# A change to a kernel

A Trainium2 kernel in raw Bass. Each change is traced through the code before it is run; then its result is given, and at the end why.

## The inputs

From the reference program:

~~~python
kernel_name = 'mk_gnn_resnorm_d2_gnn_r8_e48da5'
~~~

The reference program's inputs, by name, type and shape:

~~~text
x: float32 [6250, 128]
src: int32 [100000]
dst: int32 [100000]
L0_gnn_t: float32 [1]
L0_gnn_time_w1: float32 [1, 256]
L0_gnn_time_b1: float32 [256]
L0_gnn_time_w2: float32 [256, 256]
L0_gnn_time_b2: float32 [256]
L0_gnn_in_w: float32 [128, 256]
L0_gnn_in_b: float32 [256]
L0_gnn_gcn_w: float32 [4, 256, 256]
L0_gnn_gcn_b: float32 [4, 256]
L0_gnn_res_w1: float32 [4, 256, 256]
L0_gnn_res_b1: float32 [4, 256]
L0_gnn_res_g1: float32 [4, 256]
L0_gnn_res_be1: float32 [4, 256]
L0_gnn_res_w2: float32 [4, 256, 256]
L0_gnn_res_b2: float32 [4, 256]
L0_gnn_res_g2: float32 [4, 256]
L0_gnn_res_be2: float32 [4, 256]
L0_gnn_out_w1: float32 [256, 256]
L0_gnn_out_b1: float32 [256]
L0_gnn_out_w2: float32 [256, 128]
L0_gnn_out_b2: float32 [128]
L1_gnn_W_l: float32 [128, 128]
L1_gnn_W_r: float32 [128, 128]
L1_gnn_b: float32 [128]
L1_gnn_gamma: float32 [128]
L1_gnn_beta: float32 [128]
~~~

## The kernel

This version passes the check below. Parts that the changes do not touch are left out, as marked.

~~~python
from contextlib import ExitStack
import concourse.bass as bass
from concourse import mybir
ALU = mybir.AluOpType
ACT = mybir.ActivationFunctionType
F32 = mybir.dt.float32
F32R = mybir.dt.float32r
BF16 = mybir.dt.bfloat16
F16 = mybir.dt.float16
I32 = mybir.dt.int32
P = 128
GROUP = 8
BATCH = 16
BANKS = 8
BANK = 512
EPS = 1e-5
PAD_DST = 1 << 20
def gnn_kernel(nc: bass.Bass, a: dict, out: bass.AP):
    N, D = a["x"].shape
    E = a["src"].shape[0]
    H = a["L0_gnn_in_w"].shape[1]
    L = a["L0_gnn_gcn_w"].shape[0]
    T = -(-N // P)
    NP = T * P
    KH = H // P
    NG = NP // GROUP
    CODES = T * GROUP
    ROWS = -(-E // P)
    CW = 112
    ROWS_PAD = -(-(ROWS + 1) // CW) * CW
    CK = ROWS_PAD // CW
    PAIRS = -(-(ROWS + NG) // CW) * CW
    PK = PAIRS // CW
# ... lines 34 to 37 left out
    XB = 7
    assert T % XB == 0
    PIECES = T // XB
    TG = P // GROUP
    LAST = N - (T - 1) * P
# ... lines 43 to 49 left out
    feats = scratch("feats", (NP, 2 * H), F32)
# ... lines 51 to 53 left out
    with ctx:
        held, stages = [], []
        def sem(name):
            held.append(nc.alloc_semaphore(f"{name}_{len(stages)}"))
            return held[-1]
# ... lines 59 to 64 left out
        ident = ctx.enter_context(nc.sbuf_tensor("ident", [P, P], F32))
        deg_inv_sqrt = ctx.enter_context(nc.sbuf_tensor("deg_inv_sqrt", [P, T], F32))
        deg_inv = ctx.enter_context(nc.sbuf_tensor("deg_inv", [P, T], F32))
        banks = ctx.enter_context(nc.psum_tensor("banks", [P, BANKS * BANK], F32))
        general = ctx.enter_context(nc.sbuf_tensor("general", [1, 1], I32))
# ... lines 70 to 86 left out
        feat = ctx.enter_context(nc.sbuf_tensor("x1_parts", [P, T, 2 * D], F32R))
# ... lines 88 to 90 left out
def build_counts(nc, a, g):
    (N, E, T, NP, NG, CODES, ROWS, CW, ROWS_PAD, CK, PAIRS, PK, NV, TAIL, GB) = (
        g[k] for k in ("N", "E", "T", "NP", "NG", "CODES", "ROWS", "CW", "ROWS_PAD", "CK", "PAIRS", "PK",
                       "NV", "TAIL", "GB"))
    ident, banks, general = g["ident"], g["banks"], g["general"]
    src_rows, dst_rows, pair_table, in_degree = (g[k] for k in ("src_rows", "dst_rows", "pair_table", "in_degree"))
    counts = g["counts"][0]
    with ExitStack() as ctx:
        def sb(name, shape, dt=F32):
            return ctx.enter_context(nc.sbuf_tensor(name, shape, dt))
        def sem(name):
            return g["sem"](name)
# ... lines 103 to 109 left out
        zeros_bf = sb("zeros_bf", [P, 512], BF16)
# ... lines 111 to 140 left out
        low = sb("low", [P, PAIRS])
        tab = sb("tab", [P, 6, PK])
        tab_c = sb("tab_c", [P, 4, PK], I32)
        spare = sb("spare", [P, PK])
        s_slot = sb("s_slot", [P, PK], I32)
        tab_i = sb("tab_i", [1, 4, PAIRS], I32)
        code_iota = sb("code_iota", [P, max(CODES, P)], F16)
        part = sb("part", [P, 1])
        one_hot = sb("one_hot", [P, BATCH, CODES + 1 + P], BF16)
        block_out = sb("block_out", [P, BATCH, CODES + 1], BF16)
        most = sb("most", [P, PAIRS], BF16)
        dst_next = sb("dst_next", [CW, CK * P + 1], I32)
        falls = sb("falls", [CW, CK * P])
        odd = sb("odd", [P, 2])
        ones_f = sb("ones_f", [P, P])
        s_tail = sem("tail_made")
        s_rows = sem("rows_written")
# ... lines 158 to 171 left out
        s_turn = sem("codes_turned")
        s_copied = sem("codes_copied")
# ... lines 174 to 176 left out
        s_zero = sem("banks_zeroed")
        s_hot = sem("one_hot_ready")
        s_mm = sem("pair_multiplied")
        s_ev = sem("block_copied")
# ... lines 181 to 183 left out
        s_st = [sem(f"block_stored{u}") for u in range(BATCH)]
        block = ctx.enter_context(nc.Block())
        TURN = 4
        def load(eng, ap, most):
            _, v = nc.values_load_multi_w_load_instructions(
                ap, engines=(eng.engine,), min_val=0, max_val=most,
                skip_runtime_bounds_check_because="the tables hold no others")
            return v
        def store_blocks(eng, b, slots):
            at = load(eng, tab_i[0:1, 3, bass.ds(b * BATCH, BATCH)], NG + BATCH - 1)
# ... lines 194 to 231 left out
        def _(pool):
# ... lines 233 to 242 left out
            for k in range(PK):
                for dst, table in ((dst_e, dst_rows), (src_e, src_rows)):
                    nc.gpsimd.indirect_dma_start(dst[:, k, :], None, table,
                                                 bass.IndirectOffsetOnAxis(row_i[0:CW, k:k + 1], 0)).then_inc(s_edges, 16)
            pool.wait_ge(s_group_in, 16)
            with pool.Fori(0, PAIRS // BATCH) as b:
                store_blocks(pool, b, [u for u in range(BATCH // 2) if u % 3 == 2])
                check_blocks(pool, b, 0)
                store_blocks(pool, b, [u for u in range(BATCH // 2, BATCH) if u % 3 == 2])
                check_blocks(pool, b, 1)
        @block.vector
        def _(dve):
# ... lines 255 to 257 left out
                ins.then_inc(s_v, 1)
                dve.wait_ge(s_v, n[0])
            v = nc.vector
            v.memset(ones_bf[:], 1.0)
            v.memset(ones_f[:], 1.0)
            v.memset(odd[:], 0.0)
            v.memset(one_hot[:, :, CODES:CODES + 1], 1.0)
            v.memset(ones_row[:], 1.0)
            link(v.memset(zeros_bf[:], 0.0))
            dve.wait_ge(s_iota, 6)
            link(v.tensor_scalar(ident[:], group_iota[:, 0:P], part[:, 0:1], None, ALU.is_equal))
            dve.wait_ge(s_ends, 32)
            link(v.tensor_copy(ends[:].rearrange("q j k -> q (j k)"), ends_i[:].rearrange("q j k o -> q (j k o)")))
            for j in range(2 * CK):
                e = ends[:].rearrange("q j k -> q (j k)")[:, j:j + 1]
                last = v.tensor_scalar(below[:, j, :], bounds[0:CW, :], e, None, ALU.is_gt)
            last.then_inc(s_below, 1)
# ... lines 275 to 277 left out
            link(v.tensor_tensor(n_pairs[:], end_row[:, 1:NV], first_row[:, 0:NG], ALU.subtract))
            link(v.tensor_scalar(n_pairs[:], n_pairs[:], 1.0, None, ALU.max))
            v.tensor_tensor_scan(pair_end[:], ones_row[:], n_pairs[:], 0.0, ALU.mult, ALU.add)
            link(v.tensor_tensor(shift[:], first_row[:, 1:NV], first_row[:, 0:NG], ALU.subtract))
            link(v.tensor_tensor(shift[:], shift[:], n_pairs[:], ALU.subtract))
# ... lines 283 to 337 left out
            v.tensor_copy(deg_g[:].rearrange("q b d -> q (b d)"), banks[0:CW, 0:GB * GROUP]).then_inc(s_deg_g, 1)
            for j in range(2 * -(-PK // TURN)):
                k0 = (j // 2) * TURN
# ... lines 341 to 346 stand in the diff
                for u in range(BATCH):
                    if not first:
                        dve.wait_ge(s_mm, b + u - BATCH + 1)
                    v.tensor_scalar(one_hot[:, u, 0:CODES], code_iota[:, 0:CODES], code[:, bass.ds(b + u, 1)], None, ALU.is_equal)
                    v.tensor_scalar(one_hot[:, u, CODES + 1:], code_iota[:, 0:P], low[:, bass.ds(b + u, 1)], None,
                                    ALU.is_equal).then_inc(s_hot, 1)
            turn(0, True)
            with dve.Fori(1, PAIRS // BATCH) as b:
                turn(b, False)
            dve.wait_ge(s_checked, 2 * (PAIRS // BATCH))
            link(v.tensor_reduce(odd[:, 1:2], most[:], mybir.AxisListType.X, ALU.max))
# ... lines 358 to 363 left out
        def _(act):
            act.wait_ge(s_group_in, 16)
            act.wait_ge(s_zero, 1)
            def turn(b_no, first):
                b = b_no * BATCH
                at = load(act, tab_i[0:1, 1, bass.ds(b, BATCH)], (BANKS - 1) * BANK)
                for u in range(BATCH):
                    if not first or u:
                        act.wait_ge(s_mm, b + u)
                    if not first:
                        act.wait_ge(s_st[u], b_no * 16)
                        if u % (BATCH // 2) == 0:
                            act.wait_ge(s_checked, 2 * b_no - 1 + u // (BATCH // 2))
                    nc.scalar.activation(block_out[:, u, :], banks[:, bass.ds(at[u], CODES + 1)], ACT.Copy).then_inc(s_ev, 1)
            turn(0, True)
            with act.Fori(1, PAIRS // BATCH) as b:
                turn(b, False)
        @block.tensor
        def _(pe):
            pe.wait_ge(s_v, 1)
            pe.wait_ge(s_below, 1)
            for j in range(2):
                for lo, hi in [(x, min(x + BANK, NV)) for x in range(0, NV, BANK)]:
                    for k in range(CK):
                        last = nc.tensor.matmul(banks[:, 1024 * j + lo:1024 * j + hi], ones_bf[0:CW, :],
                                                below[:, CK * j + k, lo:hi], start=(k == 0), stop=(k == CK - 1))
            last.then_inc(s_count, 1)
            pe.wait_ge(s_hits, 1)
            for k in range(PK):
                pe.wait_ge(s_in_group, k + 1)
                for b in range(GB):
                    last = nc.tensor.matmul(banks[0:CW, b * GROUP:(b + 1) * GROUP], in_group[:, k % 2, b * CW:(b + 1) * CW],
# ... lines 396 to 400 left out
            for j in range(2 * -(-PK // TURN)):
# ... lines 402 to 404 left out
                for k in range(k0, min(k0 + TURN, PK)):
                    at = (1 + j % 4) * BANK + (k - k0) * CW
                    last = nc.tensor.transpose(banks[:, at:at + CW], (m_f, r_f)[j % 2][:, k, :], ident[0:CW, 0:CW])
                last.then_inc(s_turn, 1)
            pe.wait_ge(s_deg_g, 1)
            pe.wait_ge(s_copied, 2 * -(-PK // TURN))
            for i in range(BANKS):
                last = nc.tensor.matmul(banks[:, i * BANK:(i + 1) * BANK], zeros_bf[:, 0:P], zeros_bf[:], start=True, stop=True)
            last.then_inc(s_zero, 1)
            pe.wait_ge(s_group_in, 16)
            def turn(b_no, first):
                b = b_no * BATCH
                at = load(pe, tab_i[0:1, 0, bass.ds(b, BATCH)], (BANKS - 1) * BANK)
                after = load(pe, tab_i[0:1, 2, bass.ds(b, BATCH)], (BANKS - 1) * BANK)
                for u in range(BATCH):
                    pe.wait_ge(s_hot, b + u + 1)
                    if not first or u >= 6:
                        pe.wait_ge(s_ev, b + u - 5)
                    nc.tensor.matmul(banks[:, bass.ds(after[u], 2)], zeros_bf[:, 0:P], zeros_bf[:, 0:2], start=True, stop=True, skip_group_check=True)
                    nc.tensor.matmul(banks[:, bass.ds(at[u], CODES + 1)], one_hot[:, u, CODES + 1:], one_hot[:, u, 0:CODES + 1],
                                     start=False, stop=True, skip_group_check=True).then_inc(s_mm, 1)
            turn(0, True)
            with pe.Fori(1, PAIRS // BATCH) as b:
                turn(b, False)
            pe.wait_ge(s_odd, 1)
            pe.wait_ge(s_ev, PAIRS)
            nc.tensor.matmul(banks[:, 0:1], ones_f[:], odd[:, 1:2], start=True, stop=True).then_inc(s_odd, 1)
def build_general(nc, a, g):
    T, NG, CODES, ROWS_PAD, banks, general = (g[k] for k in ("T", "NG", "CODES", "ROWS_PAD", "banks", "general"))
    src_rows, dst_rows, in_degree, counts, end_stage = (g[k] for k in ("src_rows", "dst_rows", "in_degree", "counts", "end_stage"))
    with ExitStack() as ctx:
        def sb(name, shape, dt=F32):
            return ctx.enter_context(nc.sbuf_tensor("b_" + name, shape, dt))
        sem = g["sem"]
        R = ROWS_PAD
# ... lines 440 to 443 left out
        code_iota = sb("code_iota", [P, max(CODES, P)], F16)
        one_hot = sb("one_hot", [P, CODES + P], BF16)
        high, low = sb("high", [P, CODES], BF16), sb("low", [P, CODES], BF16)
# ... lines 447 to 477 left out
        with nc.Fori(0, NG) as group:
            s_v, s_hot, s_mm = sem("vector_step"), sem("one_hot_ready"), sem("edges_multiplied")
            s_node, s_high, s_low = sem("nodes_summed"), sem("high_made"), sem("low_made")
            s_deg, s_out, s_deg_out = sem("degree_summed"), sem("counts_stored"), sem("degree_stored")
            with nc.Block() as block:
                @block.vector
                def _(dve):
# ... lines 485 to 494 left out
                    link(v.tensor_scalar(code[:], code[:], 1.0, None, ALU.subtract))
                    link(v.tensor_scalar(rel[:], rel[:], float(GROUP), None, ALU.subtract))
                    with dve.Fori(0, R) as j:
                        dve.wait_ge(s_mm, j + 1)
                        v.tensor_scalar(one_hot[:, 0:CODES], code_iota[:, 0:CODES], code[:, bass.ds(j, 1)], None, ALU.is_equal)
                        v.tensor_scalar(one_hot[:, CODES:], code_iota[:, 0:P], r_f[:, bass.ds(j, 1)], None, ALU.is_equal).then_inc(s_hot, 1)
                    dve.wait_ge(s_mm, R + 1)
                    v.tensor_reduce(node_sum[:], banks[:, 0:CODES].rearrange("r (s d) -> r d s", d=GROUP), mybir.AxisListType.X,
                                    ALU.add).then_inc(s_node, 1)
                    dve.wait_ge(s_high, 1)
                    v.tensor_tensor(low[:], banks[:, 0:CODES], high[:], ALU.subtract).then_inc(s_low, 1)
                    dve.wait_ge(s_deg, 1)
                    v.tensor_copy(degree[:], banks[0:GROUP, BANK:BANK + 1]).then_inc(s_deg, 1)
                @block.scalar
                def _(act):
                    act.wait_ge(s_mm, R + 1)
                    nc.scalar.activation(high[:], banks[:, 0:CODES], ACT.Copy).then_inc(s_high, 1)
                @block.tensor
                def _(pe):
                    nc.tensor.matmul(banks[:, 0:BANK], zeros[:, 0:P], zeros[:, P:], start=True, stop=True, skip_group_check=True).then_inc(s_mm, 1)
                    with pe.Fori(0, R) as j:
                        pe.wait_ge(s_hot, j + 1)
                        nc.tensor.matmul(banks[:, 0:CODES], one_hot[:, CODES:], one_hot[:, 0:CODES], start=False, stop=True,
                                         skip_group_check=True).then_inc(s_mm, 1)
                    pe.wait_ge(s_node, 1)
                    nc.tensor.matmul(banks[0:GROUP, BANK:BANK + 1], node_sum[:], ones[:], start=True, stop=True).then_inc(s_deg, 1)
                @block.sync
                def _(sp):
                    for to, part, made in zip(counts, (high, low), (s_high, s_low)):
                        sp.wait_ge(made, 1)
                        sp.dma_start(to[bass.ds(group, 1)].rearrange("g r c -> r (g c)"), part[:]).then_inc(s_out, 16)
# ... lines 526 to 534 left out
    return bass.AP(tensor=ap.tensor, offset=ap.offset, ap=[[0, P]] + [list(x) for x in ap.ap])
def start_features(nc, a, g):
    T, N, D, H, KH, LAST, ident, banks, dis, deg_inv, in_degree, feats, h_rows = (
        g[k] for k in ("T", "N", "D", "H", "KH", "LAST", "ident", "banks", "deg_inv_sqrt", "deg_inv", "in_degree", "feats", "h_rows"))
    with ExitStack() as ctx:
        def sb(name, shape, dt=F32):
            return ctx.enter_context(nc.sbuf_tensor("i_" + name, shape, dt))
        def sem(name):
            return g["sem"](name)
        U = 7
# ... lines 545 to 547 left out
        time_w2 = sb("time_w2", [P, KH, H])
        b2_row = sb("b2_row", [P, H])
        inb_row = sb("inb_row", [P, H])
        in_w = sb("in_w", [P, H])
# ... lines 552 to 562 stand in the diff
        half = sb("half", [P, T])
        s_deg_in = sem("i_degrees_loaded")
        s_deg_tr = sem("i_degrees_turned")
        s_deg1 = sem("i_degrees_with_loops")
        s_half = sem("i_half_made")
        s_root = sem("i_roots_made")
        s_w = sem("i_weights")
        s_hid = sem("i_hidden")
# ... lines 571 to 577 stand in the diff
        s_mm = sem("i_multiplied")
        s_h = sem("i_h")
# ... lines 580 to 586 stand in the diff
        f_v = feats.rearrange("(t p) f -> p t f", p=P)
        h_v = h_rows.rearrange("(t p) f -> p t f", p=P)
        @block.sync
        def _(sp):
            sp.dma_start(deg_t[:], in_degree.rearrange("(t p) -> t p", p=P)).then_inc(s_deg_in, 16)
            col = lambda v: v.rearrange("(k p) -> p k", p=P)
            with nc.allow_non_contiguous_dma(reason="small columns"):
                sp.dma_start(t_col[:], broadcast_row(a["L0_gnn_t"])).then_inc(s_w, 16)
                sp.dma_start(w1_col[:], col(a["L0_gnn_time_w1"].rearrange("o f -> (o f)"))).then_inc(s_w, 16)
                sp.dma_start(b1_col[:], col(a["L0_gnn_time_b1"])).then_inc(s_w, 16)
            sp.dma_start(time_w2[:], a["L0_gnn_time_w2"].rearrange("(k p) f -> p k f", p=P)).then_inc(s_w, 16)
# ... lines 598 to 621 stand in the diff
            for k in range(KH):
# ... lines 623 to 638 stand in the diff
            nc.tensor.transpose(banks[:, 0:T], deg_t[:], ident[0:T, 0:T]).then_inc(s_deg_tr, 1)
            pe.wait_ge(s_wide, 1)
# ... lines 641 to 658 stand in the diff
            dve.wait_ge(s_deg_tr, 1)
            v.tensor_scalar(deg[:], banks[:, 0:T], 1.0, None, ALU.max)
            v.tensor_scalar(deg1[:], banks[:, 0:T], 1.0, None, ALU.add).then_inc(s_deg1, 1)
            dve.wait_ge(s_deg1, 1)
            v.reciprocal(deg_inv[:], deg[:])
            dve.wait_ge(s_hid, 1)
            for k in range(KH):
                ins = v.tensor_copy(hidden_wide[:, k, :], hidden[:, k:k + 1].to_broadcast([P, P]))
            ins.then_inc(s_wide, 1)
            dve.wait_ge(s_w, 16 * 7)
            v.tensor_tensor(c_row[:], b2_row[:], inb_row[:], ALU.add).then_inc(s_c, 1)
            dve.wait_ge(s_c, 1)
# ... lines 671 to 691 stand in the diff
            pool.wait_ge(s_half, 1)
            pool.wait_ge(s_deg1, 1)
            nc.gpsimd.tensor_tensor(dis[:], deg1[:], half[:], ALU.pow).then_inc(s_root, 1)
class Counts:
    def __init__(self, nc, ctx, g, name, planes):
        self.nc, self.g, self.planes = nc, g, planes
        T, self.PIECES, self.XB, self.TG, CODES = g["T"], g["PIECES"], g["XB"], g["TG"], g["CODES"]
        self.T = T
        self.packed = ctx.enter_context(nc.sbuf_tensor(f"{name}{planes}_" + "packed", [P, 2, self.TG, CODES], BF16))
        self.wide = ctx.enter_context(nc.sbuf_tensor(f"{name}{planes}_" + "wide", [P, self.PIECES, self.XB, P], F32R))
        self.loaded = [g["sem"](f"{name}_loaded{p}") for p in range(2)]
        self.made = [g["sem"](f"{name}_made{q}") for q in range(self.PIECES)]
        self.used = [g["sem"](f"{name}_used{q}") for q in range(self.PIECES)]
    def of_slot(self, r, m, p):
        return r * ((self.T + 1 - p) // 2) + m + 1
# ... lines 707 to 710 left out
    def piece_done(self, r, m, p, k=None):
        k = self.planes - 1 if k is None else k
        return (r * self.T + 2 * m + p) * self.planes + k + 1 + self.planes
    def load(self, sp, r, m, p, first):
        for k in range(self.planes):
            for q in range(self.PIECES):
                if self.planes == 2:
                    sp.wait_ge(self.made[q], self.piece_done(r, m, p, k) - 2)
                else:
                    sp.wait_ge(self.made[q], self.piece_done(r, 0, -1) if first else self.piece_done(r, m - 1, p))
            slot = k if self.planes == 2 else p
            sp.dma_start(self.packed[:, slot], self.g["counts"][k][bass.ds((2 * m + p) * self.TG, self.TG)].rearrange("g r c -> r g c")
                         ).then_inc(self.loaded[slot], 16)
    def convert(self, eng, copy, r, m, p, q, k=0):
# ... lines 725 to 727 left out
        elif q in (0, 1):
# ... lines 729 to 734 left out
def gcn_layers(nc, a, g, planes):
    T, N, H, KH, L, PIECES, XB, ident, banks, dis, feats, h_rows = (
        g[k] for k in ("T", "N", "H", "KH", "L", "PIECES", "XB", "ident", "banks", "deg_inv_sqrt", "feats", "h_rows"))
    assert T % 2 == 1 and KH == 2
    with ExitStack() as ctx:
        def sb(name, shape, dt=F32):
            return ctx.enter_context(nc.sbuf_tensor(f"g{planes}_" + name, shape, dt))
        def sem(name):
            return g["sem"]("g_" + name)
        cnt = Counts(nc, ctx, g, "c", planes)
        feat = sb("feat", [P, T, 2 * H], F32R)
        w_raw = sb("w_raw", [P, 3, KH, H])
        w = sb("w", [P, 3, KH, 2, H], F32R)
        rows = sb("rows", [P, 5, H])
# ... lines 749 to 755 left out
        h_b = sb("h_b", [P, H])
        h1 = sb("h1", [P, H])
# ... lines 758 to 769 left out
        parts = sb("parts", [P, 2, 2 * H], F32R)
        s_feat = [sem(f"feat_loaded{q}") for q in range(PIECES)]
        s_w = sem("weights_loaded")
        s_wh, s_wl = sem("weights_high"), sem("weights_low")
        s_const = sem("consts_made")
        s_hin = [sem(f"h_loaded{p}") for p in range(2)]
        s_st = [sem(f"tile_stored{p}") for p in range(2)]
        names = ("agg low z turn1 zh zl gcn hb h1 turn2 hh hl h1be res1 u1 st1 mv1 ve1 rs1 n1 turn3 r rh rl "
                 "res2 u2 st2 mv2 ve2 rs2 n2 m2 h2 y ph pl").split()
        S = {x: sem("s_" + x) for x in names}
        block = ctx.enter_context(nc.Block())
        bank = lambda i, w_: banks[:, i * BANK:i * BANK + w_]
        A0, B_T1, B_G, B_T2, B_R1, B_T3, B_R2 = 0, 2, 3, 4, 5, 6, 7
        GCN_B, B1, B2, G2, BE2 = range(5)
        done, before = cnt.done, cnt.before
        DVE_PIECES = (1, 3, 5)
        W_NAMES = ("L0_gnn_gcn_w", "L0_gnn_res_w1", "L0_gnn_res_w2")
        R_NAMES = ("L0_gnn_gcn_b", "L0_gnn_res_b1", "L0_gnn_res_b2", "L0_gnn_res_g2", "L0_gnn_res_be2")
        LOADS = len(W_NAMES) + len(R_NAMES) + 2
        def credit(eng, sems, n=1):
            for s in sems:
                eng.sem_inc(s, n)
        def layer(eng, l, body, before_tiles=None):
            if before_tiles:
                before_tiles(l)
            M = T // 2
            body(l, (0, 0), None, None)
            body(l, (0, 1), (0, 0), None)
            with eng.Fori(1, M) as m:
                body(l, (m, 0), (m - 1, 1), (m - 1, 0))
                body(l, (m, 1), (m, 0), (m - 1, 1))
            body(l, (M, 0), (M - 1, 1), (M - 1, 0))
            body(l, None, (M, 0), (M - 1, 1))
            body(l, None, None, (M, 0))
        def nxt(tile):
            m, p = tile
            if isinstance(m, int) and 2 * m + p == T - 1:
                return None
            return (m, 1) if p == 0 else (m + 1, 0)
        def early(tile):
# ... lines 810 to 845 stand in the diff
                    sp.dma_start(h_rows[bass.ds((2 * m + p) * P, P), :], h2[:, p]).then_inc(s_st[p], 16)
# ... lines 847 to 854 stand in the diff
        def _(pe):
            credit(pe, cnt.used, planes)
            credit(pe, [S[x] for x in "agg turn1 gcn turn2 res1 turn3 res2".split()])
            pe.wait_ge(s_const, 1)
            def turn(to, src, s, l, t, needs):
                for x in needs:
                    pe.wait_ge(S[x], done(l, *t))
                for k in range(KH):
                    ins = nc.tensor.transpose(banks[:, to * BANK + k * P:to * BANK + (k + 1) * P], src[:, k * P:(k + 1) * P], ident[:])
                ins.then_inc(S[s], 1)
# ... lines 865 to 874 left out
            def body(l, t, d1, d2):
# ... lines 876 to 922 left out
        def _(act):
# ... lines 924 to 929 left out
            def wait(x, l, t):
                act.wait_ge(S[x], done(l, *t))
# ... lines 932 to 940 left out
            def body(l, t, d1, d2):
# ... lines 942 to 945 left out
                if d1 is not None:
                    act.wait_ge(s_const, 1)
                    wait("agg", l, d1)
                    s.activation(low_sum[:], banks[:, d1[1] * BANK + H:(d1[1] + 1) * BANK], ACT.Copy,
                                 scale=dis[:, bass.ds(2 * d1[0] + d1[1], 1)]).then_inc(S["low"], 1)
# ... lines 951 to 980 left out
        def _(dve):
# ... lines 982 to 989 left out
            def wait(l, t, *xs):
                for x in xs:
                    dve.wait_ge(S[x], done(l, *t))
            def start(l):
# ... lines 994 to 996 left out
                for j in range(3):
                    ins = v.tensor_tensor(w[:, j, :, 1, :], w_raw[:, j], w[:, j, :, 0, :].bitcast(F32), ALU.subtract)
                ins.then_inc(s_wl, 1)
            def body(l, t, d1, d2):
                n = nxt(t) if t is not None else None
                for q in DVE_PIECES:
                    if planes == 2:
                        conv(l, t, q, 1)
                if d1 is not None:
                    wait(l, d1, "low")
                    v.scalar_tensor_tensor(out=z[:], in0=bank(d1[1], H), scalar=dis[:, bass.ds(2 * d1[0] + d1[1], 1)],
                                           in1=low_sum[:], op0=ALU.mult, op1=ALU.add).then_inc(S["z"], 1)
                if d2 is not None:
                    wait(l, d2, "rh")
                    v.tensor_tensor(r_l[:], r_act[:], r_h[:].bitcast(F32), ALU.subtract).then_inc(S["rl"], 1)
                if d1 is not None:
# ... lines 1013 to 1018 stand in the diff
                    wait(l, d2, "u2")
                    v.bn_stats(st2[:], u2[:]).then_inc(S["st2"], 1)
# ... lines 1021 to 1029 stand in the diff
                if d1 is not None:
                    wait(l, d1, "hh")
                    v.tensor_tensor(h1_l[:], bank(B_T2, H), h1_h[:].bitcast(F32), ALU.subtract).then_inc(S["hl"], 1)
                conv(l, n, 3)
                if d2 is not None:
                    m, p = d2
                    wait(l, d2, "m2", "h1be")
                    if not early(d2):
                        dve.wait_ge(s_st[p], 32 * (cnt.of_slot(l, m, p) - 1) + 1)
                    v.tensor_tensor(h2[:, p], m2[:], h1_be[:], ALU.add).then_inc(S["h2"], 1)
                if d1 is not None:
                    wait(l, d1, "res1")
                    v.tensor_tensor(u1[:], bank(B_R1, H), rows[:, B1], ALU.add).then_inc(S["u1"], 1)
                    wait(l, d1, "u1")
# ... lines 1044 to 1058 left out
        def _(pool):
# ... lines 1060 to 1062 left out
            def wait(l, t, *xs):
                for x in xs:
                    pool.wait_ge(S[x], done(l, *t))
# ... lines 1066 to 1073 left out
            def body(l, t, d1, d2):
                if d1 is not None:
                    m, p = d1
                    pool.wait_ge(s_hin[p], 16 * cnt.of_slot(l, m, p))
                    pool.wait_ge(S["h1"], before(l, m, p))
                    gp.tensor_tensor(h_b[:], h_in[:, p], rows[:, GCN_B], ALU.add).then_inc(S["hb"], 1)
                if d2 is not None:
                    root(l, d2, 2, mv2, ve2, rs2)
                    wait(l, d2, "n2")
                    gp.tensor_tensor(m2[:], n2[:], rows[:, G2], ALU.mult).then_inc(S["m2"], 1)
                if d1 is not None:
                    wait(l, d1, "h1")
                    pool.wait_ge(S["h2"], before(l, *d1))
                    gp.tensor_tensor(h1_be[:], h1[:], rows[:, BE2], ALU.add).then_inc(S["h1be"], 1)
                    root(l, d1, 1, mv1, ve1, rs1)
            with pool.Fori(0, L) as l:
                layer(pool, l, body, start)
def output_mlp(nc, a, g):
    T, N, D, H, KH, LAST, ident, banks, h_rows, x1_rows = (
        g[k] for k in ("T", "N", "D", "H", "KH", "LAST", "ident", "banks", "h_rows", "x1_rows"))
    with ExitStack() as ctx:
        def sb(name, shape, dt=F32):
            return ctx.enter_context(nc.sbuf_tensor("o_" + name, shape, dt))
        def sem(name):
            return g["sem"]("o_" + name)
        U = 7
        TURNS = T // U
# ... lines 1101 to 1104 left out
        h_in, x_in = sb("h_in", [P, 2, U, H]), sb("x_in", [P, 2, U, D])
# ... lines 1106 to 1111 left out
        parts = sb("parts", [P, U, 2 * D], F32R)
        s_in = [sem(f"in{p}") for p in range(2)]
        S = {x: sem(x) for x in "w b wh wl const zero turn1 ah al mm1 mid silu turn2 ch cl mm2 xb f st mv ve rs x1 ph pl out".split()}
        block = ctx.enter_context(nc.Block())
        h_v = h_rows.rearrange("(t p) f -> p t f", p=P)
        x_v = a["x"][0:(T - 1) * P, :].rearrange("(t p) d -> p t d", p=P)
# ... lines 1118 to 1145 left out
            def turn(b, src, s):
                for u in range(U):
                    for k in range(KH):
                        ins = nc.tensor.transpose(banks[:, u * BANK + k * P:u * BANK + (k + 1) * P], src[:, u, k * P:(k + 1) * P], ident[:])
                    ins.then_inc(S[s], 1)
# ... lines 1151 to 1244 left out
def sage_layer(nc, a, g, feat, act_h, planes):
    T, D, PIECES, XB, ident, banks, deg_inv, x1_rows = (
        g[k] for k in ("T", "D", "PIECES", "XB", "ident", "banks", "deg_inv", "x1_rows"))
    with ExitStack() as ctx:
        def sb(name, shape, dt=F32):
            return ctx.enter_context(nc.sbuf_tensor(f"s{planes}_" + name, shape, dt))
        def sem(name):
            return g["sem"]("s1_" + name)
        cnt = Counts(nc, ctx, g, "d", planes)
        w_raw = sb("w_raw", [P, 2, D])
# ... lines 1255 to 1261 left out
        s_feat = [sem(f"feat_loaded{q}") for q in range(PIECES)]
        s_w, s_wt, s_wtc, s_wh, s_wl = (sem(x) for x in ("w", "wt", "wtc", "wh", "wl"))
        S = {x: sem(x) for x in "low mean own turn bh bl prod pre relu".split()}
        block = ctx.enter_context(nc.Block())
        done, before = cnt.done, cnt.before
        DVE_PIECES = (1, 3, 5)
        M = T // 2
# ... lines 1269 to 1276 left out
        def nxt(tile):
            m, p = tile
            if isinstance(m, int) and 2 * m + p == T - 1:
                return None
            return (m, 1) if p == 0 else (m + 1, 0)
        def early(t):
            return isinstance(t[0], int) and t[0] == 0
        def credit(eng, sems, n=1):
# ... lines 1285 to 1298 left out
            def body(t, d1):
                n = nxt(t) if t is not None else None
                if n is not None:
                    cnt.load(sp, 0, n[0], n[1], isinstance(n[0], int) and n[0] == 0)
# ... lines 1303 to 1362 left out
            def body(t, d1):
                n = nxt(t) if t is not None else None
                for q in range(PIECES):
                    if planes == 2 and q not in DVE_PIECES:
                        conv(t, q, 1)
                conv(n, 0)
                if d1 is not None:
                    m, p = d1
                    act.wait_ge(s_wtc, 1)
                    act.wait_ge(cnt.used[PIECES - 1], cnt.piece_done(0, m, p))
                    s.activation(low_sum[:], banks[:, p * BANK + D:p * BANK + 2 * D], ACT.Copy,
                                 scale=deg_inv[:, bass.ds(2 * m + p, 1)]).then_inc(S["low"], 1)
                conv(n, 2)
                if d1 is not None:
                    act.wait_ge(S["turn"], done(0, m, p))
                    s.activation(b_h[:], banks[:, 2 * BANK:2 * BANK + 2 * D], ACT.Copy).then_inc(S["bh"], 1)
                conv(n, 4)
                if d1 is not None:
                    act.wait_ge(s_wtc, 1)
                    act.wait_ge(S["pre"], done(0, m, p))
                    s.activation(act_h[:, bass.ds(2 * m + p, 1), :].rearrange("p o f -> p (o f)"), pre[:], ACT.Relu).then_inc(S["relu"], 1)
                conv(n, 6)
# ... lines 1385 to 1400 left out
            def body(t, d1):
                n = nxt(t) if t is not None else None
                for q in DVE_PIECES:
                    if planes == 2:
                        conv(t, q, 1)
                if d1 is not None:
                    m, p = d1
                    dve.wait_ge(S["low"], done(0, m, p))
                    v.scalar_tensor_tensor(out=both[:, 0], in0=banks[:, p * BANK:p * BANK + D], scalar=deg_inv[:, bass.ds(2 * m + p, 1)],
                                           in1=low_sum[:], op0=ALU.mult, op1=ALU.add).then_inc(S["mean"], 1)
                    x = feat[:, bass.ds(2 * m + p, 1), :].rearrange("p o f -> p (o f)").bitcast(F32)
                    v.tensor_tensor(both[:, 1], x[:, 0:D], x[:, D:], ALU.add).then_inc(S["own"], 1)
                conv(n, 1)
                if d1 is not None:
                    dve.wait_ge(S["bh"], done(0, m, p))
                    v.tensor_tensor(b_l[:], banks[:, 2 * BANK:2 * BANK + 2 * D], b_h[:].bitcast(F32), ALU.subtract).then_inc(S["bl"], 1)
                conv(n, 3)
                conv(n, 5)
                if d1 is not None:
                    dve.wait_ge(S["prod"], done(0, m, p))
                    dve.wait_ge(S["relu"], before(0, m, p))
                    v.tensor_tensor(pre[:], banks[:, 3 * BANK:3 * BANK + D], b_row[:], ALU.add).then_inc(S["pre"], 1)
            turns(dve, body)
def batchnorm_out(nc, a, g, feat, act_h):
    T, N, D, LAST, banks, out = (g[k] for k in ("T", "N", "D", "LAST", "banks", "out"))
    with ExitStack() as ctx:
        def sb(name, shape, dt=F32):
            return ctx.enter_context(nc.sbuf_tensor("f_" + name, shape, dt))
        def sem(name):
            return g["sem"]("f_" + name)
        U = 7
# ... lines 1432 to 1438 left out
        mu, var, scale = sb("mu", [P, D]), sb("var", [P, D]), sb("scale", [P, D])
# ... lines 1440 to 1442 left out
        s_in, s_p, s_mask, s_sum, s_v, s_c, s_sq, s_sqm, s_sum2, s_var, s_scale, s_x2, s_fin, s_st, s_mv, s_ve, s_rs, s_y, s_out = (
            sem(x) for x in ("in part mask sum v centred sq sqm sum2 var scale x2 fin st mv ve rs y out".split()))
# ... lines 1445 to 1551 left out
~~~

## The check

Each version is built for the chip and then run in the instruction-level simulator with its race detector on. The run must end, and the outputs must be finite and agree with the reference within bounds. A version can fail by a data race, a semaphore race, a deadlock, NaN or inf, wrong values, a read of memory that it has not written, or a refusal by the build. The simulator fills memory that was never written with NaN and refuses most reads of bytes that still belong to an earlier tile.

## Change 1, to the kernel above

~~~diff
--- before.py
+++ after.py
@@ -341,6 +341,7 @@
                 w = min(TURN, PK - k0) * CW
                 dve.wait_ge(s_turn, j + 1)
                 v.tensor_copy((code, low)[j % 2][:, k0 * CW:k0 * CW + w], banks[:, (1 + j % 4) * BANK:(1 + j % 4) * BANK + w]).then_inc(s_copied, 1)
+            dve.wait_ge(s_copied, 2 * -(-PK // TURN))
             dve.wait_ge(s_group_in, 16)
             def turn(b_no, first):
                 b = b_no * BATCH
@@ -552,11 +553,11 @@
         hidden = sb("hidden", [P, KH])
         hidden_wide = sb("hidden_wide", [P, KH, P])
         c_row = sb("c_row", [P, H])
-        x_in = sb("x_in", [P, U, D])
+        x_in = sb("x_in", [P, 2, U, D])
         x_t = sb("x_t", [P, U, D])
-        h = sb("h", [P, U, H])
+        h = sb("h", [P, 2, U, H])
         y = sb("y", [P, U, H])
-        parts = sb("parts", [P, U, 2 * H], F32R)
+        parts = sb("parts", [P, 2, U, 2 * H], F32R)
         deg_t = sb("deg_t", [T, P])
         deg = sb("deg", [P, T])
         deg1 = sb("deg1", [P, T])
@@ -571,7 +572,7 @@
         s_wide = sem("i_wide")
         s_te = sem("i_time")
         s_c = sem("i_row")
-        s_x = sem("i_x_loaded")
+        s_x = [sem(f"i_x_loaded{p}") for p in range(2)]
         s_zero = sem("i_zeroed")
         s_turn = sem("i_turned")
         s_xt = sem("i_turned_copied")
@@ -580,7 +581,7 @@
         s_y = sem("i_y")
         s_hi = sem("i_high")
         s_lo = sem("i_low")
-        s_st = sem("i_stored")
+        s_st = [sem(f"i_stored{p}") for p in range(2)]
         block = ctx.enter_context(nc.Block())
         TURNS = T // U
         x_v = a["x"][0:(T - 1) * P, :].rearrange("(t p) d -> p t d", p=P)
@@ -598,24 +599,25 @@
             sp.dma_start(b2_row[:], broadcast_row(a["L0_gnn_time_b2"])).then_inc(s_w, 16)
             sp.dma_start(inb_row[:], broadcast_row(a["L0_gnn_in_b"])).then_inc(s_w, 16)
             sp.dma_start(in_w[:], a["L0_gnn_in_w"]).then_inc(s_w, 16)
-            def store(b):
+            def load_x(b):
+                if b < TURNS - 1:
+                    sp.dma_start(x_in[:, b % 2], x_v[:, b * U:(b + 1) * U, :]).then_inc(s_x[b % 2], 16)
+                    return
+                sp.wait_ge(s_zero, 1)
+                sp.dma_start(x_in[:, b % 2, 0:U - 1, :], x_v[:, b * U:T - 1, :]).then_inc(s_x[b % 2], 16)
+                sp.dma_start(x_in[0:LAST, b % 2, U - 1, :], a["x"][(T - 1) * P:N, :]).then_inc(s_x[b % 2], 16)
+            load_x(0)
+            for b in range(TURNS):
+                if b + 1 < TURNS:
+                    if b:
+                        sp.wait_ge(s_turn, U * b)
+                    load_x(b + 1)
                 sp.wait_ge(s_h, U * b + U)
-                sp.dma_start(h_v[:, bass.ds(b * U, U), :], h[:]).then_inc(s_st, 16)
+                sp.dma_start(h_v[:, b * U:(b + 1) * U, :], h[:, b % 2]).then_inc(s_st[b % 2], 16)
                 sp.wait_ge(s_lo, U * b + U)
-                sp.dma_start(f_v[:, bass.ds(b * U, U), :], parts[:].bitcast(F32)).then_inc(s_st, 16)
-            sp.dma_start(x_in[:], x_v[:, 0:U, :]).then_inc(s_x, 16)
-            store(0)
-            with sp.Fori(1, TURNS - 1) as b:
-                sp.wait_ge(s_st, 32 * b)
-                sp.dma_start(x_in[:], x_v[:, bass.ds(b * U, U), :]).then_inc(s_x, 16)
-                store(b)
-            sp.wait_ge(s_st, 32 * (TURNS - 1))
-            sp.dma_start(x_in[:, 0:U - 1, :], x_v[:, (TURNS - 1) * U:T - 1, :]).then_inc(s_x, 16)
-            sp.wait_ge(s_zero, 1)
-            sp.wait_ge(s_x, 16 * TURNS)
-            sp.dma_start(x_in[0:LAST, U - 1, :], a["x"][(T - 1) * P:N, :]).then_inc(s_x, 16)
-            store(TURNS - 1)
-            sp.wait_ge(s_st, 32 * TURNS)
+                sp.dma_start(f_v[:, b * U:(b + 1) * U, :], parts[:, b % 2].bitcast(F32)).then_inc(s_st[b % 2], 16)
+            for p in range(2):
+                sp.wait_ge(s_st[p], 32 * ((TURNS + 1 - p) // 2))
         @block.scalar
         def _(act):
             act.wait_ge(s_w, 16 * 7)
@@ -623,16 +625,22 @@
                 ins = nc.scalar.activation(hidden[:, k:k + 1], w1_col[:, k:k + 1], ACT.Silu, bias=b1_col[:, k:k + 1], scale=t_col[:, 0:1])
             ins.then_inc(s_hid, 1)
             act.wait_ge(s_root, 1)
-            with act.Fori(0, TURNS) as b:
-                for u in range(U):
+            for b in range(TURNS):
+                for u in range(U):
+                    if b:
+                        act.wait_ge(s_mm, U * (b - 1) + u + 1)
                     act.wait_ge(s_turn, U * b + u + 1)
                     nc.scalar.activation(x_t[:, u, :], banks[:, u * BANK:u * BANK + P], ACT.Copy).then_inc(s_xt, 1)
                 for u in range(U):
+                    if b:
+                        act.wait_ge(s_lo, U * (b - 1) + u + 1)
                     act.wait_ge(s_h, U * b + u + 1)
-                    nc.scalar.activation(y[:, u, :], h[:, u, :], ACT.Copy, scale=dis[:, bass.ds(b * U + u, 1)]).then_inc(s_y, 1)
+                    nc.scalar.activation(y[:, u, :], h[:, b % 2, u, :], ACT.Copy, scale=dis[:, b * U + u:b * U + u + 1]).then_inc(s_y, 1)
+                if b >= 2:
+                    act.wait_ge(s_st[b % 2], 32 * (b // 2))
                 for u in range(U):
                     act.wait_ge(s_y, U * b + u + 1)
-                    nc.scalar.activation(parts[:, u, 0:H], y[:, u, :], ACT.Copy).then_inc(s_hi, 1)
+                    nc.scalar.activation(parts[:, b % 2, u, 0:H], y[:, u, :], ACT.Copy).then_inc(s_hi, 1)
         @block.tensor
         def _(pe):
             pe.wait_ge(s_deg_in, 16)
@@ -641,18 +649,16 @@
             for k in range(KH):
                 ins = nc.tensor.matmul(banks[:, 7 * BANK:7 * BANK + H], hidden_wide[:, k, :], time_w2[:, k, :], start=(k == 0), stop=(k == KH - 1))
             ins.then_inc(s_te, 1)
-            def turn(b, loads):
-                pe.wait_ge(s_x, loads)
-                for u in range(U):
-                    nc.tensor.transpose(banks[:, u * BANK:u * BANK + P], x_in[:, u, :], ident[:]).then_inc(s_turn, 1)
+            pe.wait_ge(s_deg1, 1)
+            for b in range(TURNS):
+                pe.wait_ge(s_x[b % 2], 16 * (b // 2 + 1) + 16 * (b == TURNS - 1))
+                for u in range(U):
+                    if b:
+                        pe.wait_ge(s_h, U * (b - 1) + u + 1)
+                    nc.tensor.transpose(banks[:, u * BANK:u * BANK + P], x_in[:, b % 2, u, :], ident[:]).then_inc(s_turn, 1)
                 for u in range(U):
                     pe.wait_ge(s_xt, U * b + u + 1)
                     nc.tensor.matmul(banks[:, u * BANK + 128:u * BANK + 128 + H], x_t[:, u, :], in_w[:], start=True, stop=True).then_inc(s_mm, 1)
-            pe.wait_ge(s_deg1, 1)
-            turn(0, 16)
-            with pe.Fori(1, TURNS - 1) as b:
-                turn(b, 16 * b + 16)
-            turn(TURNS - 1, 16 * TURNS + 16)
         @block.vector
         def _(dve):
             v = nc.vector
@@ -671,21 +677,18 @@
             dve.wait_ge(s_te, 1)
             v.tensor_tensor(c_row[:], banks[:, 7 * BANK:7 * BANK + H], c_row[:], ALU.add).then_inc(s_c, 1)
             dve.wait_ge(s_c, 2)
-            def turn(b, first):
-                if not first:
-                    dve.wait_ge(s_st, 32 * b)
+            for b in range(TURNS):
+                if b == TURNS - 2:
+                    dve.wait_ge(s_turn, U * b)
+                    v.memset(x_in[:, (TURNS - 1) % 2, U - 1, :], 0.0).then_inc(s_zero, 1)
+                if b >= 2:
+                    dve.wait_ge(s_st[b % 2], 32 * (b // 2))
                 for u in range(U):
                     dve.wait_ge(s_mm, U * b + u + 1)
-                    v.tensor_tensor(h[:, u, :], banks[:, u * BANK + 128:u * BANK + 128 + H], c_row[:], ALU.add).then_inc(s_h, 1)
+                    v.tensor_tensor(h[:, b % 2, u, :], banks[:, u * BANK + 128:u * BANK + 128 + H], c_row[:], ALU.add).then_inc(s_h, 1)
                 for u in range(U):
                     dve.wait_ge(s_hi, U * b + u + 1)
-                    v.tensor_tensor(parts[:, u, H:], y[:, u, :], parts[:, u, 0:H].bitcast(F32), ALU.subtract).then_inc(s_lo, 1)
-            turn(0, True)
-            with dve.Fori(1, TURNS - 1) as b:
-                turn(b, False)
-            dve.wait_ge(s_turn, U * (TURNS - 1))
-            v.memset(x_in[:, U - 1, :], 0.0).then_inc(s_zero, 1)
-            turn(TURNS - 1, False)
+                    v.tensor_tensor(parts[:, b % 2, u, H:], y[:, u, :], parts[:, b % 2, u, 0:H].bitcast(F32), ALU.subtract).then_inc(s_lo, 1)
         @block.gpsimd
         def _(pool):
             nc.gpsimd.memset(half[:], -0.5).then_inc(s_half, 1)
@@ -810,36 +813,56 @@
             return isinstance(tile[0], int) and tile[0] == 0
         @block.sync
         def _(sp):
+            AHEAD = 2 if planes == 1 else 1
+            EARLY = PIECES - 1
+            def weight(l, j):
+                sp.dma_start(w_raw[:, j], a[W_NAMES[j]][bass.ds(l, 1)].rearrange("o (k p) f -> p (o k) f", p=P)).then_inc(s_w, 16)
+            def row(l, j):
+                sp.dma_start(rows[:, j], a[R_NAMES[j]][bass.ds(l, 1), :].to_broadcast([P, H])).then_inc(s_w, 16)
+            def load_feat(q):
+                s0 = q * XB
+                sp.dma_start(feat[:, s0:s0 + XB, :].bitcast(F32), feats[s0 * P:(s0 + XB) * P, :].rearrange("(s p) f -> p s f", p=P)
+                             ).then_inc(s_feat[q], 16)
+            def first_counts(l):
+                for t in range(AHEAD):
+                    cnt.load(sp, l, 0, t, True)
             def start(l):
-                def weight(j):
-                    sp.dma_start(w_raw[:, j], a[W_NAMES[j]][bass.ds(l, 1)].rearrange("o (k p) f -> p (o k) f", p=P)).then_inc(s_w, 16)
                 sp.wait_ge(s_st[0], 32 * l * ((T + 1) // 2) + 1)
-                weight(0)
+                row(l, 0)
                 sp.wait_ge(s_st[1], 32 * l * (T // 2) + 1)
-                for q in range(PIECES):
-                    s0 = q * XB
-                    sp.dma_start(feat[:, s0:s0 + XB, :].bitcast(F32), feats[s0 * P:(s0 + XB) * P, :].rearrange("(s p) f -> p s f", p=P)
-                                 ).then_inc(s_feat[q], 16)
-                    if q == 0:
-                        cnt.load(sp, l, 0, 0, True)
-                weight(1)
-                weight(2)
-                for j, n in enumerate(R_NAMES):
-                    sp.dma_start(rows[:, j], a[n][bass.ds(l, 1), :].to_broadcast([P, H])).then_inc(s_w, 16)
+                load_feat(EARLY)
+                for j in range(1, len(R_NAMES)):
+                    row(l, j)
                 with nc.allow_non_contiguous_dma(reason="small columns"):
                     for j, n in enumerate(("L0_gnn_res_g1", "L0_gnn_res_be1")):
                         sp.dma_start(ln1[:, j], a[n][bass.ds(l, 1), :].rearrange("o (k p) -> p (o k)", p=P)).then_inc(s_w, 16)
-            def body(l, t, d1, d2):
+            def prepare(l):
+                M = T // 2
+                sp.wait_ge(s_wl, l + 1)
+                weight(l + 1, 0)
+                sp.wait_ge(s_st[0], 32 * cnt.of_slot(l, M - 2, 0) + 1)
+                weight(l + 1, 1)
+                sp.wait_ge(s_st[1], 32 * cnt.of_slot(l, M - 2, 1) + 1)
+                weight(l + 1, 2)
+                first_counts(l + 1)
+                for q in range(EARLY):
+                    sp.wait_ge(cnt.used[q], cnt.piece_done(l, M, 0))
+                    load_feat(q)
+            def body(l, t, d1, d2, last=False):
                 if t is not None:
                     m, p = t
+                    if planes == 1 and nxt(t) is not None and nxt(nxt(t)) is not None:
+                        n = nxt(nxt(t))
+                        cnt.load(sp, l, n[0], n[1], False)
                     if early(t):
                         sp.wait_ge(S["hb"], before(l, 0, 0))
                     else:
                         sp.wait_ge(S["hb"], done(l, m - 1, p))
                     sp.dma_start(h_in[:, p], h_rows[bass.ds((2 * m + p) * P, P), :]).then_inc(s_hin[p], 16)
-                    n = nxt(t)
-                    if n is not None:
-                        cnt.load(sp, l, n[0], n[1], isinstance(n[0], int) and n[0] == 0)
+                    if planes == 2 and nxt(t) is not None:
+                        cnt.load(sp, l, nxt(t)[0], nxt(t)[1], early(nxt(t)))
+                elif d1 is not None and not last:
+                    prepare(l)
                 if d2 is not None:
                     m, p = d2
                     sp.wait_ge(S["h2"], done(l, m, p))
@@ -847,8 +870,14 @@
                     sp.wait_ge(S["pl"], done(l, m, p))
                     sp.dma_start(feats[bass.ds((2 * m + p) * P, P), :], parts[:, p].bitcast(F32)).then_inc(s_st[p], 16)
             credit(sp, s_st)
-            with sp.Fori(0, L) as l:
+            first_counts(0)
+            for q in range(EARLY):
+                load_feat(q)
+            for j in range(3):
+                weight(0, j)
+            with sp.Fori(0, L - 1) as l:
                 layer(sp, l, body, start)
+            layer(sp, L - 1, lambda *x: body(*x, last=True), start)
             for p in range(2):
                 sp.wait_ge(s_st[p], 32 * L * ((T + 1 - p) // 2) + 1)
         @block.tensor
@@ -1013,6 +1042,9 @@
                     wait(l, d1, "zh")
                     v.tensor_tensor(z_l[:], bank(B_T1, H), z_h[:].bitcast(F32), ALU.subtract).then_inc(S["zl"], 1)
                 conv(l, n, 1)
+                if d1 is not None:
+                    wait(l, d1, "gcn", "hb")
+                    v.tensor_tensor(h1[:], bank(B_G, H), h_b[:], ALU.add).then_inc(S["h1"], 1)
                 if d2 is not None:
                     wait(l, d2, "res2")
                     v.tensor_tensor(u2[:], bank(B_R2, H), rows[:, B2], ALU.add).then_inc(S["u2"], 1)
@@ -1021,9 +1053,6 @@
                     dve.wait_ge(s_const, 1)
                     wait(l, d2, "st2")
                     v.bn_aggr(mv2[:], st2[:]).then_inc(S["mv2"], 1)
-                if d1 is not None:
-                    wait(l, d1, "gcn", "hb")
-                    v.tensor_tensor(h1[:], bank(B_G, H), h_b[:], ALU.add).then_inc(S["h1"], 1)
                 if d2 is not None:
                     wait(l, d2, "rs2", "mv2")
                     v.tensor_scalar(n2[:], u2[:], mv2[:, 0:1], rs2[:, 0:1], ALU.subtract, ALU.mult).then_inc(S["n2"], 1)
~~~

### Trace

1. Hunks in order.
- build_counts vector: one added wait on `s_copied`.
- start_features: `x_in`, `h` and `parts` gain a slot dimension of 2, `s_x` and `s_st` become pairs, and the `Fori` loops on SP, ACT, PE and DVE become unrolled loops over `TURNS` with finer waits.
- gcn_layers sync: weights, feature pieces 0..PIECES-2 and first counts are prefetched by `prepare`; `planes == 1` loads counts two tiles ahead; the last layer is peeled.
- gcn_layers DVE: the `h1` add moves ahead of `u2`, `st2` and `mv2`.

2. build_counts. `dve.wait_ge(s_copied, 2 * -(-PK // TURN))` follows the loop in which DVE itself issues exactly that many copies, each with `then_inc(s_copied, 1)`. PE already waits for the same value. The copies depend on `s_turn` only, so the wait is reachable. It puts the writes of `code` and `low` before the scalar-operand reads in `turn`; the Trainium skill states that consecutive Vector instructions do not make a same-engine read-after-write safe. Sound.

3. Sizes. `XB = 7`, with DVE pieces (1, 3, 5) and ACT pieces 0, 2, 4, 6, gives PIECES = 7 and T = 49. `assert ... KH == 2` gives H = 256. In start_features U = 7 and TURNS = 7. The transpose of `x_in[:, b % 2, u, :]` into P columns fits D = 128. `h` becomes 14336 bytes per partition, `parts` 28672 and `x_in` 7168. Growth is 24.5 KiB. The full total cannot be formed, but the visible part is far from 208 KiB.

4. Are `x_in` slots reused too soon? Trip b = 0 loads slot 1 with no wait, as it is unused. At b = 1, SP waits `s_turn` 7 before load 2 into slot 0, so block 0 has been transposed. At b = 5, SP waits 35, then `s_zero`, before loading block 6 into slot 0. DVE's memset at b == TURNS - 2 = 5 waits `s_turn` 35, so block 4 has left slot 0. PE's last wait is 16*(3+1)+16 = 80: loads 0, 2, 4 and the two parts of 6 make five times 16. SP's wait for `s_zero` at b = 5 needs only DVE to finish b = 4, whose stores SP has already passed. The counts match.

5. Do banks collide in start_features? The transpose of block b into bank u waits for `s_h` at U*(b-1)+u+1, so DVE has read that bank's previous product. The matmul waits for `s_xt`, so ACT has read the transpose. DVE reads after `s_mm`. Bank 7 holds only the time product. Each bank is handed over in turn.

6. Reuse of `h`, `y`, `parts` and `x_t`. At b = 2 DVE and ACT wait `s_st[0]` 32, which both stores of block 0 complete; block 2's stores come later, as they need this turn's `s_h`. At b = 6 the value is 96, for blocks 0, 2, 4. `y` waits for `s_lo` of the previous block, and `x_t` waits for `s_mm`. The final waits, 32*4 and 32*3, cover all seven blocks. Nothing is left open here.

7. Prefetched weights. `weight(l + 1, 0)` waits `s_wl` l+1, the last printed step that reads `w_raw` in layer l. `s_w` gets 3 + 7 = 10 loads per layer, equal to LOADS, and the extra three are issued after the layer's full count was consumed by the conversion. Layer 0's three are issued before the loop. The exact `s_w` wait lines are left out.

8. Feature prefetch: could pieces 0..5 be loaded before layer l stored them? They are tiles 0..41. `prepare` waits `s_st[0]` for slot of (22, 0), tile 44, and `s_st[1]` for (22, 1), tile 45. Tile 46's store is already issued, but its `h2` waited for tile 44's count (`dve.wait_ge(s_st[p], 32 * (cnt.of_slot(l, m, p) - 1) + 1)`), so that count is unambiguous. The overwrite of `feat` waits `cnt.used[q]` for (M, 0). Piece 6 stays in `start`, after all stores. Closed.

9. Moved `h1`. It needs `gcn` and `hb` of d1, and pool's `hb` comes first in pool's body, before its root work. Nothing it waits for needs `u2` of d2 in DVE's later order, as far as printed lines show. The `pool.wait_ge(S["h1"], before(...))` for `hb` concerns the earlier tile.

10. Two-ahead counts, planes == 1. In `body`: `if planes == 1 and nxt(t) is not None and nxt(nxt(t)) is not None`, then `cnt.load(sp, l, n[0], n[1], False)`. First trips: t = (0,0) loads (1,0), waiting for `made` of tile 0; t = (0,1) loads (1,1). A middle trip t = (m,0) loads (m+1,0). These fit slot p.

11. What of the last loop trip? M = 24, and `eng.Fori(1, M)` ends at m = 23. There t = (m,1) is tile 47. `nxt` returns `(m + 1, 0)`, tile 48. `nxt` of that tests `isinstance(m, int) and 2 * m + p == T - 1`; m + 1 is a loop value, not an int, so it returns `(m + 1, 1)`, tile 49. Tiles run 0..48. The guard never stops this, because it sees one symbolic body for all trips. Previously a single `nxt` gave tile 48, which was right.

12. Is the load of tile 49 harmless? It reads groups 784..799. NG = 784, and the block stores address up to `NG + BATCH - 1` = 799, so it may lie within `counts`; the allocation is left out. It writes `self.packed[:, 1]` and increments `loaded[1]` by 16. Its `made` wait, for tile 47, is met. Slot 1 thus gets 25 loads per layer where `of_slot` counts 24 odd tiles.

13. Follow to `prepare(l)`. `first_counts(l + 1)` loads tile 1 into `packed[:, 1]` after waits on `s_wl`, `s_st` and `made` for tile 48. Tile 48 uses slot 0. None of these waits is on `loaded[1]`, which the stray DMA raises. Two DMAs therefore write the same bytes with no wait on `loaded[1]` between them; the Trainium skill states that DMAs on one queue or engine are not ordered, and that the ordering a kernel author has is the completion semaphore. Further, if the left-out convert wait uses `of_slot`, layer 1's tile 1 waits for 16*25 = 400, which the stray load can supply, so that wait alone would not hold ACT and DVE until its real load has landed.

14. planes == 2 keeps one `nxt` and is unaffected; which variant runs is chosen in left-out lines, one plane being the natural case.

15. Weighing: start_features and the prefetch waits hold. The stray tile-49 load happens on each one-plane layer, and no wait on `loaded[1]` stands between it and the next layer's load of the same slot. A data race on `packed[:, 1]` is met first, at the end of layer 0; the disturbed `loaded[1]` count, a semaphore fault, comes after it. The forecast is a data race.

Verdict before the run: it fails with a data race (chance of passing: 8 in 100).

### Result

The version failed with a data race.

~~~text
RaceCondition: Single-core race (core 0)
READ(c1_packed) without proper synchronization with prior op WRITE(c1_packed) that updates c_loaded1_7 to 432, but this READ only waited on c_loaded1_7 >= 416 since its last clear or decrement (65 increments before that are not counted). The prior op is SDMA packets on HWDGE queue of SP (qSPDynamicHW) engines 0,1,2,3,4,5,6,7,8,9,10,11,12,13,14,15 (#1356 on engine 0).
Prior Instruction I-5827 :  SP DMACopy wait:S[c_made6_7]>=R[SP_tmp_5818] out=[dt.bfloat16@c1_packed_set+6272:[[12544, 128], [392, 16], [1, 392]]] in=[dt.bfloat16@counts0_set+2408448:[[392, 128], [50176, 16], [1, 392]]] queue=qSPDynamicHW mode=Copy oob_is_err=True cce_op=AluOpType.bypass single_packet=False ant_dge_precooked=True  update:S[c_loaded1_7]+=16
Current Instruction I-6839 : ACT Activation wait:S[c_used0_7]>=R[Activation_tmp_6836] out=[dt.float32r@c1_wide_set:[[6272, 128], [8, 16], [128, 7], [1, 8]]] in=[dt.bfloat16@c1_packed_set+6272:[[12544, 128], [392, 16], [1, 56]], 0, 1, 0] func=ActivationFunctionType.Copy  update:S[c_made0_7]++1
~~~

## Trying a fix

Steps 11 to 13 found it. `c_loaded1_7` at 416 is `of_slot(1, 1, 1)` = 26; the tile-49 load makes layer 1's tile 3 the 27th, 432, so the Activation read `c1_packed` too early. SP's last trip must be peeled, giving `nxt` integers.

~~~diff
--- before.py
+++ after.py
@@ -793,5 +793,5 @@
             for s in sems:
                 eng.sem_inc(s, n)
-        def layer(eng, l, body, before_tiles=None):
+        def layer(eng, l, body, before_tiles=None, peel=0):
             if before_tiles:
                 before_tiles(l)
@@ -799,5 +799,8 @@
             body(l, (0, 0), None, None)
             body(l, (0, 1), (0, 0), None)
-            with eng.Fori(1, M) as m:
+            with eng.Fori(1, M - peel) as m:
+                body(l, (m, 0), (m - 1, 1), (m - 1, 0))
+                body(l, (m, 1), (m, 0), (m - 1, 1))
+            for m in range(M - peel, M):
                 body(l, (m, 0), (m - 1, 1), (m - 1, 0))
                 body(l, (m, 1), (m, 0), (m - 1, 1))
@@ -877,6 +880,6 @@
                 weight(0, j)
             with sp.Fori(0, L - 1) as l:
-                layer(sp, l, body, start)
-            layer(sp, L - 1, lambda *x: body(*x, last=True), start)
+                layer(sp, l, body, start, 1)
+            layer(sp, L - 1, lambda *x: body(*x, last=True), start, 1)
             for p in range(2):
                 sp.wait_ge(s_st[p], 32 * L * ((T + 1 - p) // 2) + 1)
~~~

With m = 23 an integer, `nxt(nxt((23, 1)))` is None, while (23, 0) still loads tile 48. Slot 1 then gets 24 loads per layer, as `of_slot` counts, and every wait names its own load. Other engines keep their loops. The failing run had reached layer 1, so startup and the moved `h1` already passed there. Remaining risk lies in later layers and in left-out waits around the prefetches, which the first fault could have hidden. Chance of passing: 83 in 100.

The patched version passed the check.

The pass confirms that the tile-49 load was the fault and that the prefetch waits hold in the simulator; the patched version was not run on a chip. The patch cures it, keeping the two-ahead loads. It unrolls one trip on SP, for `planes == 2` too, which had no fault. "must be peeled" is too strong: the odd tile's load could also be issued from the next body, where one `nxt` suffices, though then only one tile ahead.

## Why change 1 failed

Where nothing else orders the read after its load, a reader's threshold has to be at least the value that its own load brings the semaphore to, so the loads issued per slot must match `of_slot`. The message reports such a read: its wait stopped at 416, below the 432 of the write it needs. Before the change a single `nxt` at the last trip gave the real last tile, and count and formula agreed.

A chip could be harmed too: a count that is already met by an earlier load does not show that this load's data landed.

The trace in hindsight. Steps 11 to 13 decided it. Step 15's order was not borne out: "the disturbed `loaded[1]` count, a semaphore fault, comes after it". The disturbed count is itself the reported data race, a read in layer 1, and not the two writes at the end of layer 0. Step 13 named tile 1; the message names tile 3 and does not say why not tile 1.

Step 13's wait value rested on the left-out convert, and the message's wait fits it. Step 14's one plane was a guess, now confirmed by the buffer's name. On step 12's doubt about the bounds of `counts`, no refusal stopped the run before this race.

To carry over. When a prefetch distance grows inside a loop with a symbolic index, run the last trip by hand and check that a build-time end guard can still fire there. Then compare the loads issued per slot with the formula that the readers wait on.
